# A change to a kernel

A Trainium2 kernel in Tile for eight cores. Each change is traced through the code before it is run; then its result is given, and at the end why.

## The inputs

From the reference program:

~~~python
kernel_name = 'mk_hybrid_d1_jaxref_r8_ff9226'
~~~

The reference program's inputs, by name, type and shape, before any split over the cores:

~~~text
L0_attn_a_x: bfloat16 [1, 1024, 256]
L0_attn_a_norm_w: bfloat16 [256]
L0_attn_a_wq: bfloat16 [2048, 256]
L0_attn_a_wk: bfloat16 [2048, 256]
L0_attn_a_wv: bfloat16 [2048, 256]
L0_attn_a_wo: bfloat16 [256, 2048]
L0_attn_a_qA: bfloat16 [16, 256]
L0_attn_a_qB: bfloat16 [2048, 16]
L0_attn_a_kA: bfloat16 [16, 256]
L0_attn_a_kB: bfloat16 [2048, 16]
L0_attn_a_vA: bfloat16 [16, 256]
L0_attn_a_vB: bfloat16 [2048, 16]
L0_attn_a_oA: bfloat16 [16, 2048]
L0_attn_a_oB: bfloat16 [256, 16]
L0_attn_b_Wq: bfloat16 [256, 2048]
L0_attn_b_Wk: bfloat16 [256, 512]
L0_attn_b_Wv: bfloat16 [256, 512]
L0_attn_b_Wo: bfloat16 [2048, 256]
L0_ffn_gate_w: bfloat16 [16, 256]
L0_ffn_w_gate: bfloat16 [16, 176, 256]
L0_ffn_w_up: bfloat16 [16, 176, 256]
L0_ffn_w_down: bfloat16 [16, 256, 176]
L0_ffn_sw_gate: bfloat16 [352, 256]
L0_ffn_sw_up: bfloat16 [352, 256]
L0_ffn_sw_down: bfloat16 [256, 352]
~~~

## The kernel

This version passes the check below. Parts that the changes do not touch are left out, as marked.

~~~python
import numpy as np
import ml_dtypes
import concourse.bass as bass
from concourse import mybir
from concourse.masks import make_identity
BF = mybir.dt.bfloat16
F32 = mybir.dt.float32
I32 = mybir.dt.int32
AF = mybir.ActivationFunctionType
ALU = mybir.AluOpType
AX = mybir.AxisListType
CORES = ("core_a", "core_b", "hbm")
NEG = -1.0e30
NORM_A = 64.0
NORM_B = 512.0
ALL = [list(range(8))]
def input_shard_spec():
    rows = (CORES, None)
    cols = (None, CORES)
    return {
        "L0_attn_a_x": (None, CORES, None),
        "L0_attn_a_wq": rows, "L0_attn_a_wk": rows, "L0_attn_a_wv": rows,
# ... lines 23 to 29 left out
def _rope(n, half):
    theta = 1.0 / 10000.0 ** (np.arange(half, dtype=np.float32) / half)
    f = np.arange(n, dtype=np.float32)[None, :] * theta[:, None]
    return np.cos(f), np.sin(f)
def _tables():
    bf = ml_dtypes.bfloat16
# ... lines 36 to 50 left out
    misc = np.concatenate([m_a, m_a, mt_a, mt_a, m_b, mt_b, mt_b], 1)
    return rope_a.astype(bf), np.concatenate([cos_b, sin_b], 1).astype(bf), misc.astype(bf)
def kernel(tc, ins, outs):
    nc = tc.nc
    pid = nc.sync.partition_id()
    g_ = {k.replace("L0_", ""): v for k, v in ins.items()}
    rope_a_np, rope_b_np, misc_np = _tables()
    rope_a_d = nc.inline_tensor(rope_a_np, name="rope_a_tab")
# ... lines 59 to 61 left out
    with tc.sbuf_pool(name="const", bufs=1) as cp, tc.sbuf_pool(name="work", bufs=2) as wp, tc.manual_schedule(engines=order):
        early = tc.sbuf_pool(name="early", bufs=1)
        ep = early.__enter__()
        warm = cp.tile([128, 2], F32, name="warm")
        nc.vector.memset(warm[:], 0.0)
        nc.scalar.activation(warm[0:1, 0:1], warm[0:1, 1:2], AF.Exp)
        A3 = ep.tile([128, 4, 256], BF, name="A3")
        nc.vector.memset(A3[:], 0.0)
        BT = ep.tile([128, 4, 2, 128], BF, name="BT")
        nc.vector.memset(BT[:], 0.0)
        ld = nc.sync.dma_start
        x_own = cp.tile([128, 256], BF, name="x_own")
        ld(out=x_own[:], in_=g_["attn_a_x"][0, :, :])
        w3 = cp.tile([128, 3, 2, 256], BF, name="w3")
        B3 = ep.tile([128, 4, 2, 16], BF, name="B3")
        nw = cp.tile([128, 2], BF, name="nw")
        rope_a = ep.tile([128, 2, 1024], BF, name="rope_a")
# ... lines 79 to 87 left out
        wo_n = cp.tile([128, 2, 256], BF, name="wo_n")
# ... lines 89 to 93 left out
        def load_gu(n):
            t = ep.tile([128, 3, 256], BF, name=f"n_{n}")
            src = g_[f"ffn_w_{n}"][:, :, :].rearrange("e i h -> (e i) h")
            ld(out=t[:, 0:2, :], in_=src[0:256, :].rearrange("(c p) h -> p c h", p=128))
            ld(out=t[0:96, 2, :], in_=src[256:352, :])
            ld(out=t[96:128, 2, :], in_=g_[f"ffn_sw_{n}"][bass.ds(pid * 32, 32), :])
            gn[n] = t
        misc = cp.tile([128, 1152], BF, name="misc")
        mask_a = misc[:, 0:384]
        maskT_a = misc[:, 384:768]
        mask_b = misc[:, 768:896]
        load_gu("gate")
        ld(out=rope_a[:, :, 512:1024], in_=rope_src[:, :, 512:1024])
        load_gu("up")
        ld(out=maskT_a, in_=misc_d[:, 384:768])
        dn = ep.tile([128, 2, 384], BF, name="dn")
# ... lines 110 to 112 left out
        for n in ("gate", "up"):
            r = cp.tile([96, 256], BF, name=f"r_{n}")
            ld(out=r[:], in_=g_[f"ffn_sw_{n}"][256:352, :])
            grem[n] = r
        drem = cp.tile([128, 2, 96], BF, name="drem")
        ld(out=drem[:], in_=g_["ffn_sw_down"][:, 256:352].rearrange("(c p) i -> p c i", p=128))
        gw_n = cp.tile([16, 256], BF, name="gw_n")
# ... lines 120 to 122 left out
        wqb = cp.tile([128, 2, 4, 64], BF, name="wqb")
        ld(out=wqb[:], in_=g_["attn_b_Wq"][:, :].rearrange("(c p) (h j) -> p c h j", p=128, h=4))
        wkb = cp.tile([128, 2, 64], BF, name="wkb")
        ld(out=wkb[:], in_=g_["attn_b_Wk"][:, :].rearrange("(c p) j -> p c j", p=128))
        wvb = cp.tile([128, 2, 64], BF, name="wvb")
        ld(out=wvb[:], in_=g_["attn_b_Wv"][:, :].rearrange("(c p) j -> p c j", p=128))
        rope_b = cp.tile([128, 2, 1024], BF, name="rope_b")
        wob = cp.tile([128, 16, 256], BF, name="wob")
        mhalf = cp.tile([128, 2], F32, name="mhalf")
        nc.gpsimd.memset(mhalf[:], -0.5)
        ident = cp.tile([128, 128], BF, name="ident")
        make_identity(nc, ident[:])
        ones = cp.tile([128, 128], BF, name="ones")
        nc.gpsimd.memset(ones[:], 1.0)
        def stats(x):
            st = wp.tile([128, 6], F32, tag="st", name="st")
            nc.vector.bn_stats(st[:], x)
            mv = wp.tile([128, 2], F32, tag="mv", name="mv")
            nc.vector.bn_aggr(mv[:], st[:])
            return mv
        def rstd(mv):
            ve = wp.tile([128, 1], F32, tag="ve", name="ve")
            nc.vector.tensor_scalar(ve[:], mv[:, 1:2], 1e-5, None, op0=ALU.add)
            r = wp.tile([128, 1], F32, tag="r", name="r")
            nc.gpsimd.tensor_tensor(r[:], ve[:], mhalf[:, 0:1], op=ALU.pow)
            return r
        def gather(dst, src, pat, kind, **kw):
            with tc.collective(replica_groups=ALL, shared_outs=[dst[:]], sems=1, **kw) as cc:
                inc = cc.remote_dma_broadcast_einops(dst[:], src[:], remote_sem=cc.sems[0], **{kind: pat})
                cc.wait_inc(cc.sems[0], inc, acquire=[dst[:]])
        def heat(pp, tag, n, bufs):
            p = pp.tile([128, 512], F32, tag=tag, name="heat", bufs=bufs)
            for _ in range(n):
                nc.tensor.matmul(p[:], ident[:], w3[:, 1, :, :], start=True, stop=True)
        def last_pool():
            return next(i for i in reversed(nc.cur_bb.bb.instructions) if i.engine == mybir.EngineType.Pool)
        def open_y(pp, base):
            y = pp.tile([128, 256], F32, tag="w", name="y")
            nc.tensor.matmul(y[:], ident_f[:], base[:], start=True, stop=False)
            return y
        woT = cp.tile([128, 8, 2, 256], BF, name="woT")
        GT = cp.tile([128, 8, 2, 384], BF, name="GT")
        UT = cp.tile([128, 8, 2, 384], BF, name="UT")
        DT = cp.tile([128, 8, 3, 256], BF, name="DT")
        gwT = cp.tile([128, 2, 16], F32, name="gwT")
        dremT = cp.tile([96, 256], BF, name="dremT")
        rT = {n: cp.tile([128, 2, 96], BF, name=f"rT_{n}") for n in ("gate", "up")}
        osend = cp.tile([128, 8, 2, 128], BF, name="osend")
        orecv = cp.tile([128, 8, 2, 128], BF, name="orecv")
        xres = cp.tile([128, 256], F32, name="xres")
        py = tc.psum_pool(name="py", bufs=1)
        yp = py.__enter__()
        with tc.psum_pool(name="p1", bufs=1) as pp:
            def ps(shape, tag, dt=F32, bufs=1):
                return (yp if tag == "w" else pp).tile(shape, dt, tag=tag, name=tag, bufs=bufs)
            def b_transposed(i, tag, bufs=1):
                pb = ps([16, 2, 128], tag, BF, bufs)
                for c in range(2):
                    nc.tensor.transpose(pb[:, c, :], B3[:, i, c, :], ident[:])
                nc.scalar.activation(BT[0:16, i, :, :], pb[:], AF.Copy, scale=1.0 / 16)
            def fold(dst, w_nat, i, scale, tag, eng):
                p = ps([128, 2, 256], tag, bufs=2)
                for oc in range(2):
                    for rc in range(2):
                        o = p[:, oc, rc * 128:(rc + 1) * 128]
                        nc.tensor.matmul(o, w_nat[:, rc, oc * 128:(oc + 1) * 128], ident[:], start=True, stop=False)
                        nc.tensor.matmul(o, A3[:, i, oc * 128:(oc + 1) * 128], BT[:, i, rc, :], start=False, stop=True)
                if eng is nc.vector:
                    nc.vector.tensor_scalar(dst, p[:], scale, None, op0=ALU.mult)
                else:
                    nc.scalar.activation(dst, p[:], AF.Copy, scale=scale)
            b_transposed(1, "w")
            nwf = cp.tile([128, 2], F32, name="nwf")
# ... lines 196 to 198 left out
            vv = wp.tile([128, 2], F32, tag="vv", name="vv")
            nc.vector.tensor_scalar(vv[:, 0:1], mv[:, 1:2], 1.0 + 1e-6, 1e-11, op0=ALU.mult, op1=ALU.add)
            nc.vector.tensor_scalar(vv[:, 1:2], mv[:, 1:2], 1e-5, None, op0=ALU.add)
            rs = wp.tile([128, 2], F32, tag="rs", name="rs")
            nc.gpsimd.tensor_tensor(rs[:], vv[:], mhalf[:], op=ALU.pow)
            h_own = wp.tile([128, 256], BF, tag="h_own", name="h_own")
            nc.vector.tensor_scalar(h_own[:], x_own[:], mv[:, 0:1], rs[:, 0:1], op0=ALU.subtract, op1=ALU.mult)
            pt = ps([128, 2, 128], "pt", BF)
            for c in range(2):
                nc.tensor.transpose(pt[:, c, :], h_own[:, c * 128:(c + 1) * 128], ident[:])
            hT_own = cp.tile([128, 2, 128], BF, name="hT_own")
            for c in range(2):
                nc.vector.tensor_scalar(hT_own[:, c, :], pt[:, c, :], nwf[:, c:c + 1], None, op0=ALU.mult)
            hT = cp.tile([128, 8, 2, 128], BF, name="hT")
            gather(hT, hT_own, "R p c f -> S p R c f", "repeat")
            xhat = wp.tile([128, 256], F32, tag="xhat", name="xhat")
            nc.vector.tensor_scalar(xhat[:], x_own[:], mv[:, 0:1], rs[:, 1:2], op0=ALU.subtract, op1=ALU.mult)
            nc.vector.tensor_tensor(xres[:], xhat[:], x_own[:], op=ALU.add)
            one_c = cp.tile([128, 1], F32, name="one_c")
            nc.gpsimd.memset(one_c[:], 1.0)
            va = ep.tile([128, 8, 2, 130], BF, name="va")
            nc.gpsimd.memset(va[:, :, :, 128:129], 1.0)
            vb = cp.tile([128, 8, 66], BF, name="vb")
            nc.gpsimd.memset(vb[:, :, 64:65], 1.0)
            ident2 = cp.tile([128, 192], BF, name="ident2")
            nc.gpsimd.tensor_copy(ident2[:, 0:128], ident[:])
            nc.gpsimd.tensor_copy(ident2[:, 128:192], ident[:, 0:64])
            ident_f = cp.tile([128, 128], F32, name="ident_f")
            nc.gpsimd.tensor_copy(ident_f[:], ident[:])
            wT = ep.tile([128, 3, 2, 256], BF, name="wT")
            fold(wT[:, 1, :, :], w3[:, 1, :, :], 1, 128.0 ** -0.25, "pj", nc.scalar)
            fold(wT[:, 0, :, :], w3[:, 0, :, :], 0, 128.0 ** -0.25, "pj", nc.vector)
            woT_own = cp.tile([128, 2, 256], BF, name="woT_own")
            b_transposed(2, "o", 2)
            heat(pp, "st", 2, 2)
            KT = ep.tile([128, 2, 1024], BF, name="KT")
            QT = ep.tile([128, 2, 1024], BF, name="QT")
            raws = {}
            sqs = {}
            pool_last = []
            pT_bufs = [ep.tile([128, 2, 256], BF, name=f"pT{i}") for i in range(3)]
            for one in pT_bufs:
                nc.gpsimd.memset(one[:, :, 192:256], 0.0)
            def proj(i, h, g):
                p = ps([128, 512], "pj", bufs=2)
                for dc in range(2):
                    nc.tensor.matmul(p[:], wT[:, i, dc, h * 128:(h + 1) * 128], hT[:, 4 * g:4 * g + 4, dc, :], start=(dc == 0), stop=(dc == 1))
                raw = ep.tile([128, 512], BF, tag="raw", name="raw", bufs=8)
                nc.scalar.copy(raw[:], p[:])
                raws[i, h, g] = raw
                if g or h:
                    t1 = wp.tile([128, 512], BF, tag="t1", name="t1", bufs=6)
                    pool_last.append(nc.gpsimd.tensor_tensor(t1[:], raw[:], rope_a[:, 0, g * 512:(g + 1) * 512], op=ALU.mult))
                    t1s[i, h, g] = t1
            t1s = {}
            t2s = {}
            def rot_m(i, h, g):
                raw, ts = raws[i, h, g], slice(g * 512, (g + 1) * 512)
                t2 = t2s[i, h, g] = wp.tile([128, 512], BF, tag="t2", name="t2", bufs=4)
                if (i, h, g) not in t1s:
                    t1s[i, h, g] = wp.tile([128, 512], BF, tag="t1", name="t1", bufs=6)
                    nc.vector.tensor_tensor(t1s[i, h, g][:], raw[:], rope_a[:, 0, ts], op=ALU.mult)
                nc.vector.tensor_tensor(t2[0:64, :], raw[64:128, :], rope_a[64:128, 1, ts], op=ALU.mult)
                nc.vector.tensor_tensor(t2[64:128, :], raw[0:64, :], rope_a[0:64, 1, ts], op=ALU.mult)
            def rot_a(i, h, g):
                nc.vector.tensor_tensor((QT, KT)[i][:, h, g * 512:(g + 1) * 512], t1s[i, h, g][:], t2s[i, h, g][:], op=ALU.add)
            def square(i, h, g, eng):
                sq = ep.tile([128, 512], BF, tag="sq", name="sq", bufs=8)
                raw = raws[i, h, g]
                if eng is nc.scalar:
                    nc.scalar.activation(sq[:], raw[:], AF.Square)
                else:
                    eng.tensor_tensor(sq[:], raw[:], raw[:], op=ALU.mult)
                sqs[i, h, g] = sq
            def v_proj(t):
                p = ps([128, 256], "pj", bufs=2)
                for dc in range(2):
                    nc.tensor.matmul(p[:], hT[:, t, dc, :], wT[:, 2, dc, :], start=(dc == 0), stop=(dc == 1))
                nc.scalar.copy(va[:, t, :, 0:128], p[:].rearrange("p (h d) -> p h d", h=2))
            wsh = {}
            def prep_gu(n, c):
                if c == 0:
                    wsh[n] = cp.tile([128, 2, 384], BF, name=f"sh_{n}")
                p = ps([128, 3, 128], "w", BF)
                for b in range(3):
                    nc.tensor.transpose(p[:, b, :], gn[n][:, b, c * 128:(c + 1) * 128], ident[:])
                nc.scalar.copy(wsh[n][:, c, :], p[:].rearrange("p a b -> p (a b)"))
            dsh = cp.tile([128, 3, 256], BF, name="dsh")
            def prep_d(b):
                p = ps([128, 2, 128], "pj", BF, 2)
                for c in range(2):
                    nc.tensor.transpose(p[:, c, :], dn[:, c, b * 128:(b + 1) * 128], ident[:])
                nc.scalar.copy(dsh[:, b, :], p[:].rearrange("p a b -> p (a b)"))
            def prep_r(n):
                p = ps([128, 2, 96], "pj", BF, 2)
                for c in range(2):
                    nc.tensor.transpose(p[:, c, :], grem[n][:, c * 128:(c + 1) * 128], ident[0:96, 0:96])
                nc.scalar.copy(rT[n][:], p[:])
            def prep_misc():
                p = ps([96, 256], "pj", BF, 2)
                for c in range(2):
                    nc.tensor.transpose(p[:, c * 128:(c + 1) * 128], drem[:, c, :], ident[:])
                nc.scalar.copy(dremT[:], p[:])
                p = ps([128, 2, 16], "pj", BF, 2)
                for c in range(2):
                    nc.tensor.transpose(p[:, c, :], gw_n[:, c * 128:(c + 1) * 128], ident[0:16, 0:16])
                nc.scalar.copy(gwT[:], p[:])
            live = {}
            def score_mms(st, t, last):
                q = slice(t * 128, (t + 1) * 128)
                nc.tensor.matmul(st[:].rearrange("p a b -> p (a b)"), ident[:], maskT_a, start=True, stop=False, skip_group_check=True)
                for h in range(2):
                    nc.tensor.matmul(st[:, h, 0:128], KT[:, h, q], QT[:, h, q], start=False, stop=last, skip_group_check=True)
                    if t:
                        nc.tensor.matmul(st[:, h, 128:192], KT[:, h, (t - 1) * 128:t * 128], QT[:, h, t * 128:t * 128 + 64], start=False, stop=last, skip_group_check=True)
            def st_s(t):
                st = ps([128, 2, 192], "st", bufs=2)
                score_mms(st, t, True)
                pT = pT_bufs[t % 3]
                nc.scalar.activation(pT[:, :, 0:192], st[:], AF.Exp)
                live[t] = pT
            def st_c(t):
                pT = live[t]
                o = ps([128, 2, 130], "o", bufs=2)
                for h in range(2):
                    nc.tensor.matmul(o[:, h, 0:129], pT[:, h, 0:128], va[:, t, h, 0:129], start=True, stop=(t == 0))
                    if t:
                        nc.tensor.matmul(o[:, h, 0:129], pT[:, h, 128:256], va[:, t - 1, h, 0:129], start=False, stop=True)
                rc = wp.tile([128, 2], F32, tag="rc", name="rc")
                nc.vector.reciprocal(rc[:], o[:, :, 128])
                live[t] = (o, rc)
            def st_n(t):
                o, rc = live[t]
                on = wp.tile([128, 2, 128], BF, tag="on", name="on", bufs=3)
                nc.vector.tensor_tensor(on[:], o[:, :, 0:128], rc[:].unsqueeze(2).to_broadcast([128, 2, 128]), op=ALU.mult)
                live[t] = on
            def st_d(t, eng=None):
                on = live[t]
                pt = ps([128, 2, 128], "pt", BF)
                for h in range(2):
                    nc.tensor.transpose(pt[:, h, :], on[:, h, :], ident[:])
                if eng is nc.vector:
                    nc.vector.tensor_copy(osend[:, t, :, :], pt[:])
                else:
                    nc.scalar.copy(osend[:, t, :, :], pt[:])
            wq2 = cp.tile([128, 2, 4, 128], BF, name="wq2")
            wk2 = cp.tile([128, 2, 128], BF, name="wk2")
            def norms():
                nmp = ps([128, 8, 4], "st", bufs=2)
                for g in range(2):
                    for i, h in HEADS:
                        for t in range(4):
                            nc.tensor.matmul(nmp[:, 4 * g + t, 2 * i + h:2 * i + h + 1], sqs[i, h, g][:, t * 128:(t + 1) * 128], ones[:, 0:1], start=True, stop=True, skip_group_check=True)
                nmax = wp.tile([128, 1], F32, tag="nmax", name="nmax")
                nc.vector.reduce_max(nmax[:], nmp[:].rearrange("p a b -> p (a b)"), axis=AX.X)
                viol = wp.tile([128, 1], BF, tag="viol", name="viol")
                nc.vector.tensor_scalar(viol[:], nmax[:], NORM_A, None, op0=ALU.is_gt)
                return viol
            HEADS = ((1, 0), (0, 0), (1, 1), (0, 1))
            K0, Q0, K1, Q1 = HEADS
            def spread(items, stream):
                with tc.collective(replica_groups=ALL, shared_outs=[d[:] for d, _ in items], sems=len(items), stream=stream) as cc:
                    for k, (dst, src) in enumerate(items):
                        inc = cc.remote_dma_broadcast_einops(dst[:], src[:], remote_sem=cc.sems[k], repeat="R p c f -> S p R c f")
                        cc.wait_inc(cc.sems[k], inc, acquire=[dst[:]])
            proj(*K0, 0)
            proj(*Q0, 0)
            rot_m(*K0, 0)
            proj(*K1, 0)
            rot_m(*Q0, 0)
            rot_a(*K0, 0)
            proj(*Q1, 0)
            fold(wT[:, 2, :, :], w3[:, 2, :, :], 2, 1.0, "st", nc.scalar)
            prep_gu("gate", 0)
            rot_m(*K1, 0)
            rot_a(*Q0, 0)
            proj(*K0, 1)
            prep_gu("gate", 1)
            rot_m(*Q1, 0)
            rot_a(*K1, 0)
            proj(*Q0, 1)
            v_proj(0)
            rot_m(*K0, 1)
            rot_a(*Q1, 0)
            proj(*K1, 1)
            st_s(0)
            v_proj(1)
            rot_m(*Q0, 1)
            rot_a(*K0, 1)
            square(*Q1, 0, nc.vector)
            square(*K0, 1, nc.vector)
            proj(*Q1, 1)
            st_s(1)
            v_proj(2)
            st_c(0)
            st_n(0)
            b_transposed(3, "o", 2)
            fold(woT_own[:], wo_n, 3, 1.0, "pj", nc.scalar)
            rot_m(*K1, 1)
            rot_a(*Q0, 1)
            square(*Q0, 1, nc.vector)
            st_s(2)
            v_proj(3)
            st_c(1)
            st_n(1)
            prep_gu("up", 0)
            rot_m(*Q1, 1)
            rot_a(*K1, 1)
            st_s(3)
            st_d(0)
            st_c(2)
            prep_gu("up", 1)
            spread([(GT, wsh["gate"]), (woT, woT_own), (UT, wsh["up"])], "w")
            sent = last_pool()
            with tc.issue_after(pool_last[-1].ins), tc.issue_after(sent):
                for i, h, g in (K0 + (0,), Q0 + (0,), K1 + (0,)):
                    square(i, h, g, nc.gpsimd)
            st_n(2)
            rot_a(*Q1, 1)
            v_proj(4)
            st_d(1)
            v_proj(5)
            st_c(3)
            st_n(3)
            square(*K1, 1, nc.vector)
            square(*Q1, 1, nc.vector)
            st_s(4)
            v_proj(6)
            st_d(2)
            st_s(5)
            v_proj(7)
            st_c(4)
            st_n(4)
            prep_r("gate")
            st_d(3)
            st_s(6)
            st_c(5)
            st_n(5)
            prep_r("up")
            st_d(4)
            st_s(7)
            st_c(6)
            st_n(6)
            prep_misc()
            st_d(5)
            viol = norms()
            st_c(7)
            st_n(7)
            st_d(6)
            pv = ps([1, 1], "st", bufs=2)
            nc.tensor.matmul(pv[:], viol[:], ones[:, 0:1], start=True, stop=True)
            flag = wp.tile([1, 1], I32, tag="flag", name="flag")
            nc.vector.tensor_copy(flag[:], pv[:])
            heat(pp, "pj", 2, 2)
            st_d(7)
            heat(pp, "pj", 1, 2)
            y = open_y(yp, xres)
            fv = nc.values_load(flag[0:1, 0:1], min_val=0, max_val=128)
            def with_max(t, q, k, v, dst):
                lo = 0 if t else 64
                s = ps([128, 2, 192], "st", bufs=2)
                for h in range(2):
                    nc.tensor.matmul(s[:, h, lo:192], ident[:], mask_a[:, h * 192 + lo:(h + 1) * 192], start=True, stop=False)
                    nc.tensor.matmul(s[:, h, lo:192], q[:, h, :], k[:, h, 64 + lo:256], start=False, stop=True)
                nm = wp.tile([128, 2], F32, tag="nm", name="nm")
                nc.vector.tensor_reduce(nm[:], s[:, :, lo:192], axis=AX.X, op=ALU.max, negate=True)
                dg = wp.tile([128, 2, 192], BF, tag="dg", name="dg")
                for h in range(2):
                    nc.vector.tensor_scalar(dg[:, h, :], ident2[:], nm[:, h:h + 1], None, op0=ALU.mult)
                n = 192 if t else 128
                st = ps([128, 2, 192], "st", bufs=2)
                nc.tensor.matmul(st[:].rearrange("p a b -> p (a b)"), ident[:], maskT_a, start=True, stop=False, skip_group_check=True)
                for h in range(2):
                    nc.tensor.matmul(st[:, h, 0:128], k[:, h, 128:256], q[:, h, :], start=False, stop=False, skip_group_check=True)
                    if t:
                        nc.tensor.matmul(st[:, h, 128:192], k[:, h, 0:128], q[:, h, 0:64], start=False, stop=False, skip_group_check=True)
                nc.tensor.matmul(st[:].rearrange("p a b -> p (a b)"), ones[:], dg[:].rearrange("p a b -> p (a b)"), start=False, stop=True, skip_group_check=True)
                pT = pT_bufs[0]
                nc.scalar.activation(pT[:, :, 0:n], st[:, :, 0:n], AF.Exp)
                o = ps([128, 2, 130], "o", bufs=2)
                for h in range(2):
                    nc.tensor.matmul(o[:, h, 0:129], pT[:, h, 0:128], v[:, 1, h, 0:129], start=True, stop=(t == 0))
                    if t:
                        nc.tensor.matmul(o[:, h, 0:129], pT[:, h, 128:256], v[:, 0, h, 0:129], start=False, stop=True)
                rc = wp.tile([128, 2], F32, tag="rc", name="rc")
                nc.vector.reciprocal(rc[:], o[:, :, 128])
                live["f"] = (o, rc)
                st_n("f")
                pt = ps([128, 2, 128], "pt", BF)
                for h in range(2):
                    nc.tensor.transpose(pt[:, h, :], live["f"][:, h, :], ident[:])
                nc.scalar.copy(dst, pt[:])
            with tc.If(fv > 0):
                def window(first, last, q0, v0):
                    q = ep.tile([128, 2, 128], BF, name="fq")
                    k = ep.tile([128, 2, 256], BF, name="fk")
                    v = ep.tile([128, 2, 2, 130], BF, name="fv")
                    nc.vector.tensor_copy(q[:], q0)
                    nc.vector.tensor_copy(k[:, :, 256 - last:256], first)
                    nc.vector.tensor_copy(v[:, 2 - last // 128:2, :, 0:129], v0)
                    return q, k, v
                with_max(0, *window(KT[:, :, 0:128], 128, QT[:, :, 0:128], va[:, 0:1, :, 0:129]), osend[:, 0, :, :])
                with tc.For_i(1, 8, 1) as i:
                    q, k, v = window(KT[:, :, bass.ds(i * 128 - 128, 256)], 256, QT[:, :, bass.ds(i * 128, 128)], va[:, bass.ds(i - 1, 2), :, 0:129])
                    with_max(1, q, k, v, osend[:, bass.ds(i, 1), :, :].rearrange("p a c f -> p (a c) f"))
            for b in range(3):
                prep_d(b)
                if b < 2:
                    heat(pp, "pj", 1, 2)
        early.__exit__(None, None, None)
        late = tc.sbuf_pool(name="late", bufs=1)
        lp = late.__enter__()
        def out_proj(y, o_all, w_all):
            for r in range(16):
                nc.tensor.matmul(y[:], o_all[:, r // 2, r % 2, :], w_all(r), start=False, stop=(r == 15))
        def ffn(pp, y, after_stats=None):
# ... lines 515 to 517 left out
            for c in range(2):
                xc = wp.tile([128, 128], F32, tag="fxc", name="fxc")
                nc.vector.tensor_scalar(xc[:], y[:, c * 128:(c + 1) * 128], mv[:, 0:1], None, op0=ALU.subtract)
                pt = pp.tile([128, 128], F32, tag="hT", name="xT", bufs=2)
                nc.tensor.transpose(pt[:], xc[:], ident_f[:])
                xb.append(wp.tile([128, 128], BF, tag="fxb", name="fxb"))
# ... lines 524 to 528 left out
            for c in range(2):
                xf.append(wp.tile([128, 128], F32, tag="fxf", name="fxf"))
                nc.vector.tensor_copy(xf[c][:], xT[c][:])
            live = {}
            def gate(k):
                n = 96 if k == 0 else 384
                g = pp.tile([128, 512], F32, tag="g", name="g", bufs=2)
                for dc in range(2):
                    nc.tensor.matmul(g[:, 0:n], xb[dc][:], rT["gate"][:, dc, :] if k == 0 else GT[:, k - 1, dc, :], start=(dc == 0), stop=(dc == 1))
                live["g", k] = g
            def up(k):
                n = 96 if k == 0 else 384
                u = pp.tile([128, 512], F32, tag="u", name="u", bufs=3)
                for dc in range(2):
                    nc.tensor.matmul(u[:, 0:n], xb[dc][:], rT["up"][:, dc, :] if k == 0 else UT[:, k - 1, dc, :], start=(dc == 0), stop=(dc == 1))
                live["u", k] = u
            def silu(k):
                n = 96 if k == 0 else 384
                sg = wp.tile([128, 384], BF, tag="sg", name="sg", bufs=6)
                nc.scalar.activation(sg[:, 0:n], live["g", k][:, 0:n], AF.Silu, scale=r[:])
                live["s", k] = sg
            def hold_u(k):
                us = wp.tile([128, 384], BF, tag="us", name="us", bufs=3)
                nc.scalar.copy(us[:], live["u", k][:, 0:384])
                live["u", k] = us
            def mul_t(k):
                u, sg = live["u", k], live["s", k]
                h = wp.tile([128, 384], BF, tag="h", name="h", bufs=3)
                if k == 0:
                    nc.vector.scalar_tensor_tensor(h[:, 0:96], sg[:, 0:96], r[:], u[:, 0:96], op0=ALU.mult, op1=ALU.mult)
                else:
                    R = k - 1
# ... lines 561 to 563 left out
                p = pp.tile([128, 3, 128], BF, tag="hT", name="hT", bufs=2)
                for b in range(nb):
                    nc.tensor.transpose(p[0:m, b, :], h[:, b * 128:b * 128 + m], ident[:])
                ht = wp.tile([128, 3, 128], BF, tag="ht", name="ht", bufs=3)
                nc.scalar.copy(ht[0:m, 0:nb, :], p[0:m, 0:nb, :])
                live["h", k] = ht
            def down(k):
                ht = live["h", k]
                if k == 0:
                    nc.tensor.matmul(y[:], ht[0:96, 0, :], dremT[:], start=False, stop=True, skip_group_check=True)
                else:
                    for b in range(3):
                        nc.tensor.matmul(y[:], ht[:, b, :], DT[:, k - 1, b, :], start=False, stop=False, skip_group_check=True)
            gate(1)
            lg = pp.tile([128, 16], F32, tag="hT", name="lg", bufs=2)
            for c in range(2):
                nc.tensor.matmul(lg[:], xf[c][:], gwT[:, c, :], start=(c == 0), stop=(c == 1))
            lgs = wp.tile([128, 16], F32, tag="lgs", name="lgs")
            nc.vector.tensor_copy(lgs[:], lg[:])
            lg = lgs
            up(1)
            gate(2)
            up(2)
            rh = wp.tile([128, 2], F32, tag="rh", name="rh")
            nc.vector.tensor_scalar(rh[:, 0:1], r[:], 0.5, None, op0=ALU.mult)
            m8 = wp.tile([128, 8], F32, tag="m8", name="m8")
            nc.vector.max(m8[:], lg[:])
            nmx = wp.tile([128, 1], F32, tag="nmx", name="nmx")
# ... lines 592 to 594 left out
            th = wp.tile([128, 16], F32, tag="th", name="th")
            nc.scalar.activation(th[:], lg[:], AF.Tanh, bias=nmx[:], scale=rh[:, 0:1])
            silu(2)
            hold_u(2)
            gate(3)
            silu(3)
            up(3)
            hold_u(3)
            for k in (4, 5):
                gate(k)
                silu(k)
                up(k)
            nc.vector.memset(m8[:, 4:8], 3.0e38)
            rep = wp.tile([128, 16], F32, tag="rep", name="rep")
            nc.vector.match_replace(rep[:], m8[:], lg[:], -3.0e38)
            sel = wp.tile([128, 16], F32, tag="sel", name="sel")
            nc.vector.tensor_tensor(sel[:], rep[:], lg[:], op=ALU.not_equal)
            den = wp.tile([128, 16], F32, tag="den", name="den")
            nc.vector.tensor_scalar(den[:], th[:], -1.0, 1.0, op0=ALU.mult, op1=ALU.add)
            es = wp.tile([128, 16], F32, tag="es", name="es")
            nc.vector.scalar_tensor_tensor(es[:], th[:], 1.0, sel[:], op0=ALU.add, op1=ALU.mult)
            nc.vector.reciprocal(den[:], den[:])
            sume = wp.tile([128, 1], F32, tag="sume", name="sume")
            nc.vector.scalar_tensor_tensor(es[:], es[:], 1.0, den[:], op0=ALU.mult, op1=ALU.mult, accum_out=sume[:])
            rsum = wp.tile([128, 1], F32, tag="rsum", name="rsum")
            nc.vector.reciprocal(rsum[:], sume[:])
            cw = wp.tile([128, 16], F32, tag="cw", name="cw")
            nc.vector.tensor_scalar(cw[:], es[:], rsum[:], r[:], op0=ALU.mult, op1=ALU.mult)
            for x in (1, "6", 2, -1, 3, -2, 4, "7", -3, 5, "8", -4, 6, "0", -5, 7, -6, 8, -7, "m", -8, "d"):
# ... lines 624 to 627 left out
                elif isinstance(x, str):
                    gate(int(x))
                    silu(int(x))
                    up(int(x))
                elif x > 0:
                    mul_t(x)
                else:
                    down(-x)
            return live["h", 0]
        with tc.psum_pool(name="p2", bufs=1) as pp:
            gather(orecv, osend, "R p S c f -> S p R c f", "rearrange")
            nc.scalar.activation(warm[0:1, 0:1], osend[0:1, 7, 1, 0:1], AF.Silu)
            with tc.issue_after(last_pool()):
                spread([(DT, dsh)], "d")
                nc.gpsimd.tensor_copy(wk2[:, :, 0:64], wkb[:])
                nc.gpsimd.tensor_copy(wk2[:, :, 64:96], wkb[:, :, 32:64])
                nc.gpsimd.tensor_copy(wk2[:, :, 96:128], wkb[:, :, 0:32])
                nc.gpsimd.tensor_copy(wq2[:, :, :, 0:64], wqb[:])
                nc.gpsimd.tensor_copy(wq2[:, :, :, 64:96], wqb[:, :, :, 32:64])
                nc.gpsimd.tensor_copy(wq2[:, :, :, 96:128], wqb[:, :, :, 0:32])
            out_proj(y, orecv, lambda r: woT[:, r // 2, r % 2, :])
            def fetch_b(x):
                nc.vector.tensor_copy(rope_b[0:1, 0, 0:1], x[0:1, 0:1])
                nc.vector.tensor_copy(wob[0:1, 0, 0:1], x[0:1, 0:1])
# ... lines 652 to 654 left out
            rope_k = lp.tile([128, 1024], BF, name="rope_k")
            nc.gpsimd.tensor_copy(rope_k[0:64, :], rope_b[0:64, 0, :])
            nc.gpsimd.tensor_copy(rope_k[64:128, :], rope_b[64:128, 1, :])
            nc.scalar.activation(warm[0:1, 1:2], last[0:1, 0, 0:1], AF.Exp)
            heat(pp, "g", 6, 2)
            mv = stats(y[:])
            r = rstd(mv)
            xn = wp.tile([128, 256], BF, tag="bxn", name="bxn")
            nc.vector.tensor_scalar(xn[:], y[:], mv[:, 0:1], r[:], op0=ALU.subtract, op1=ALU.mult)
            pt = pp.tile([128, 2, 128], BF, tag="hT", name="bxT", bufs=2)
            for c in range(2):
                nc.tensor.transpose(pt[:, c, :], xn[:, c * 128:(c + 1) * 128], ident[:])
            bT_own = cp.tile([128, 2, 128], BF, name="bT_own")
            nc.vector.tensor_copy(bT_own[:], pt[:])
            x2 = cp.tile([128, 256], F32, name="x2")
# ... lines 670 to 674 left out
        Kb = lp.tile([128, 1024], BF, name="Kb")
        Qs = lp.tile([128, 8, 4, 128], BF, name="Qs")
        sq_k = lp.tile([128, 1024], BF, name="sq_k")
        sq_q = lp.tile([128, 8, 4, 128], BF, name="sq_q")
        osend2, orecv2 = osend, orecv
        ORDER = [7, 6, 0, 5, 1, 4, 3, 2]
        with tc.psum_pool(name="p3", bufs=1) as pp:
            def k_mm(t0, nt, p):
                n = nt * 128
                for dc in range(2):
                    nc.tensor.matmul(p, wk2[:, dc, :], bT[:, t0:t0 + nt, dc, :], start=(dc == 0), stop=(dc == 1))
                return p
            def k_raw(nt, p):
                n = nt * 128
                raw = wp.tile([128, 512], BF, tag="raw2", name="raw2", bufs=2)
                nc.scalar.copy(raw[:, 0:n], p)
                return raw[:, 0:n]
            def k_mul(t0, nt, p):
                n = nt * 128
                tt = wp.tile([128, 512], BF, tag="t2", name="tk", bufs=4)
                nc.vector.tensor_tensor(tt[:, 0:n], p, rope_k[:, t0 * 128:t0 * 128 + n], op=ALU.mult)
                return tt
            def k_add(t0, nt, tt):
                ts, n = slice(t0 * 128, (t0 + nt) * 128), nt * 128
                for d in range(2):
                    nc.vector.tensor_tensor(Kb[64 * d:64 * d + 64, ts], tt[0:64, 0:n], tt[64:128, 0:n], op=ALU.add)
            def q_mm(t):
                p = pp.tile([128, 4, 128], F32, tag="pj", name="qq", bufs=2)
                for h in range(4):
                    for dc in range(2):
                        nc.tensor.matmul(p[:, h, :], wq2[:, dc, h, :], bT[:, t, dc, :], start=(dc == 0), stop=(dc == 1))
                return p
            def q_mul(t, p):
                nc.vector.tensor_tensor(Qs[:, t, :, :], p[:], rope_k[:, t * 128:(t + 1) * 128].unsqueeze(1).to_broadcast([128, 4, 128]), op=ALU.mult)
            def q_tile(t):
                q_mul(t, q_mm(t))
            def v_mm(t0, nt):
                p = pp.tile([128, 4, 64], F32, tag="pj", name="pj", bufs=2)
                for t in range(nt):
                    for dc in range(2):
                        nc.tensor.matmul(p[:, t, :], bT[:, t0 + t, dc, :], wvb[:, dc, :], start=(dc == 0), stop=(dc == 1))
                nc.scalar.copy(vb[:, t0:t0 + nt, 0:64], p[:, 0:nt, :])
            def square_k():
                nc.vector.tensor_tensor(sq_k[:], Kb[:], Kb[:], op=ALU.mult)
            def square_q(t):
                nc.vector.tensor_tensor(sq_q[:, t, :, :], Qs[:, t, :, :], Qs[:, t, :, :], op=ALU.mult)
            def chunks(t):
                if t == 7:
                    return [[0, 1], [2, 3], [7, 6], [5, 4]]
                kbs = list(range(t, -1, -1))
                return [kbs[i:i + 2] for i in range(0, t + 1, 2)]
            def score(t, kbs, bias=None):
                st = pp.tile([128, 2, 512], F32, tag="stb", name="stb", bufs=2)
                n = len(kbs)
                q = Qs[:, t, :, :].rearrange("p h q -> p (h q)")
                for j, kb in enumerate(kbs):
                    nc.tensor.matmul(st[:, j, :], Kb[:, kb * 128:(kb + 1) * 128], q, start=True, stop=(bias is None))
                    if bias is not None:
                        nc.tensor.matmul(st[:, j, :], ones[:], bias[:].rearrange("p a b -> p (a b)"), start=False, stop=True)
                pT = wp.tile([128, 2, 512], BF, tag="pTb", name="pTb", bufs=4)
                nc.scalar.activation(pT[:, 0:n, :], st[:, 0:n, :], AF.Exp, scale=0.125)
                if kbs[0] == t:
                    d = pT[:, 0, :].rearrange("p (h q) -> p h q", h=4)
                    nc.gpsimd.affine_select(out=d, in_=d, pattern=[[0, 4], [1, 128]], compare_op=ALU.is_ge, fill=0.0, base=0, channel_multiplier=-1)
                return pT
            acc = {}
            def open_o(t):
                bank = pp.tile([128, 512], F32, tag="o", name="o", bufs=2)
                acc[t] = bank[:, 0:264].rearrange("p (h d) -> p h d", h=4), bank[:, 264:392].bitcast(BF).rearrange("p (c q) -> p c q", c=2)
                return acc[t][0]
            def values(t, kbs, pT):
                flat = [kb for c in chunks(t) for kb in c]
                o = open_o(t) if kbs[0] == flat[0] else acc[t][0]
                for j, kb in enumerate(kbs):
                    for h in range(4):
                        nc.tensor.matmul(o[:, h, 0:65], pT[:, j, h * 128:(h + 1) * 128], vb[:, kb, 0:65], start=(kb == flat[0] and h == 0), stop=(kb == flat[-1]), skip_group_check=True)
            def finish_o(t):
                o = acc[t][0]
                rc = wp.tile([128, 4], F32, tag="rcb", name="rcb")
                nc.vector.reciprocal(rc[:], o[:, :, 64])
                on = wp.tile([128, 4, 64], BF, tag="onb", name="onb")
                nc.vector.tensor_tensor(on[:], o[:, :, 0:64], rc[:].unsqueeze(2).to_broadcast([128, 4, 64]), op=ALU.mult)
                return on
            def send_o(t, on, dst=None):
                pt = pp.tile([128, 2, 128], BF, tag="pj", name="oT", bufs=2)
                for c in range(2):
                    nc.tensor.transpose(pt[:, c, :], on[:, 2 * c:2 * c + 2, :].rearrange("p a b -> p (a b)"), ident[:])
                nc.vector.tensor_copy(osend2[:, t, :, :] if dst is None else dst, pt[:])
            nmp = {}
            def norms_k():
                nmp["p"] = pp.tile([128, 8, 5], F32, tag="pj", name="nmb", bufs=2)
                for t in range(8):
                    nc.tensor.matmul(nmp["p"][:, t, 4:5], sq_k[:, t * 128:(t + 1) * 128], ones[:, 0:1], start=True, stop=True, skip_group_check=True)
            def norms_q(ts):
                for t in ts:
                    for h in range(4):
                        nc.tensor.matmul(nmp["p"][:, t, h:h + 1], sq_q[:, t, h, :], ones[:, 0:1], start=True, stop=True, skip_group_check=True)
            def norms_b():
                nmax = wp.tile([128, 1], F32, tag="nmax", name="nmax")
                nc.vector.reduce_max(nmax[:], nmp["p"][:].rearrange("p a b -> p (a b)"), axis=AX.X)
                viol = wp.tile([128, 1], BF, tag="viol", name="viol")
                nc.vector.tensor_scalar(viol[:], nmax[:], NORM_B, None, op0=ALU.is_gt)
                nmp["v"] = viol
            def flag_b():
                pv = pp.tile([1, 1], F32, tag="pj", name="pv", bufs=2)
                nc.tensor.matmul(pv[:], nmp["v"][:], ones[:, 0:1], start=True, stop=True)
                flag = wp.tile([1, 1], I32, tag="flag", name="flag")
                nc.vector.tensor_copy(flag[:], pv[:])
                nmp["f"] = flag
            todo = [(t, kbs) for t in ORDER for kbs in chunks(t)]
            todo[-3], todo[-2] = todo[-2], todo[-3]
            extra = {}
            def at(i, f):
                extra.setdefault(i, []).append(f)
            bank = lambda: pp.tile([128, 512], F32, tag="pj", name="pj", bufs=2)
            pk = pp.tile([128, 2, 512], F32, tag="stb", name="pk", bufs=2)
# ... lines 791 to 817 left out
            def drain_one():
                t, kbs, pT = pend.pop(0)
                values(t, kbs, pT)
                if kbs == chunks(t)[-1]:
                    fin.append((i, t, finish_o(t)))
            fv2 = None
            for i, (t, kbs) in enumerate(todo):
# ... lines 825 to 833 left out
                if i == len(todo) - 1:
                    fv2 = nc.values_load(nmp["f"][0:1, 0:1], min_val=0, max_val=128)
            while pend:
                drain_one()
# ... lines 838 to 840 left out
            with tc.If(fv2 > 0):
                late_r = lp.tile([128, 1920], BF, name="late_r")
                late_c = lp.tile([128, 1920], BF, name="late_c")
                for m, pattern, base, mult in ((late_r, -1, 896, 1), (late_c, 1, -896, -1)):
                    nc.gpsimd.memset(m[:], 0.0)
                    nc.gpsimd.affine_select(out=m[:], in_=m[:], pattern=[[pattern, 1920]], compare_op=ALU.is_ge, fill=NEG, base=base, channel_multiplier=mult)
                with tc.For_i(0, 8, 1) as i:
                    qt = lp.tile([128, 4, 128], BF, name="qt")
                    nc.vector.tensor_copy(qt[:], Qs[:, bass.ds(i, 1), :, :].rearrange("p a h q -> p (a h) q"))
                    row = lp.tile([128, 2, 512], BF, name="row")
                    nc.vector.tensor_copy(row[:].rearrange("p a b -> p (a b)"), late_r[:, bass.ds(896 - i * 128, 1024)])
                    col = lp.tile([128, 8, 128], BF, name="col")
                    nc.vector.tensor_copy(col[:].rearrange("p a b -> p (a b)"), late_c[:, bass.ds(i * 128, 1024)])
                    nm = wp.tile([128, 4], F32, tag="nmb", name="nmb")
                    for x in range(4):
                        s = pp.tile([128, 2, 512], F32, tag="stb", name="stb", bufs=2)
                        for k in range(2):
                            nc.tensor.matmul(s[:, k, :], qt[:, x, :], Kb[:, k * 512:(k + 1) * 512], start=True, stop=False)
                            nc.tensor.matmul(s[:, k, :], ident[:], row[:, k, :], start=False, stop=True)
                        nc.vector.tensor_reduce(nm[:, x:x + 1], s[:].rearrange("p a b -> p (a b)"), axis=AX.X, op=ALU.max, negate=True)
                    dg = wp.tile([128, 4, 128], BF, tag="dgb", name="dgb")
                    for x in range(4):
                        nc.vector.tensor_scalar(dg[:, x, :], ident[:], nm[:, x:x + 1], None, op0=ALU.mult)
                    o = open_o("f")
                    for c in range(4):
                        st = pp.tile([128, 2, 512], F32, tag="stb", name="stb", bufs=2)
                        for j in range(2):
                            m = 2 * c + j
                            kb = 7 - m
                            nc.tensor.matmul(st[:, j, :], Kb[:, kb * 128:(kb + 1) * 128], qt[:].rearrange("p h q -> p (h q)"), start=True, stop=False)
                            nc.tensor.matmul(st[:, j, :], ones[:], dg[:].rearrange("p h q -> p (h q)"), start=False, stop=False)
                            nc.tensor.matmul(st[:, j, :], ident[:], col[:, m, :].unsqueeze(1).to_broadcast([128, 4, 128]), start=False, stop=True)
                        pT = wp.tile([128, 2, 512], BF, tag="pTb", name="pTb", bufs=4)
                        nc.scalar.activation(pT[:], st[:], AF.Exp, scale=0.125)
                        for j in range(2):
                            kb = 7 - 2 * c - j
                            for h in range(4):
                                nc.tensor.matmul(o[:, h, 0:65], pT[:, j, h * 128:(h + 1) * 128], vb[:, kb, 0:65], start=(kb == 7 and h == 0), stop=(kb == 0), skip_group_check=True)
                    send_o("f", finish_o("f"), osend2[:, bass.ds(i, 1), :, :].rearrange("p a c f -> p (a c) f"))
        with tc.psum_pool(name="p4", bufs=1) as pp:
# ... lines 881 to 886 left out
            x4 = cp.tile([128, 256], BF, name="x4")
            nc.vector.tensor_copy(x4[:], y[:])
            parts = ((0, 32), (32, 64), (64, 96), (96, 128))
            every = [lp.tile([b - a, 8, 256], BF, name=f"every{a}") for a, b in parts]
            with tc.collective(replica_groups=ALL, shared_outs=[e[:] for e in every], sems=len(parts)) as cc:
                for c, (a, b) in enumerate(parts):
                    inc = cc.remote_dma_broadcast_einops(every[c][:], x4[a:b, :], remote_sem=cc.sems[c], repeat="R p f -> S p R f")
# ... lines 894 to 899 left out
~~~

## The check

Each version is built for the chip and then run in the instruction-level simulator with its race detector on. The run must end, and the outputs must be finite and agree with the reference within bounds. A version can fail by a data race, a semaphore race, a deadlock, NaN or inf, wrong values, a read of memory that it has not written, or a refusal by the build. The simulator fills memory that was never written with NaN and refuses most reads of bytes that still belong to an earlier tile. Tile gives a tile its slot at its first write; tiles of one tag take their slots in the order in which the code first writes them, while other ready work may be reordered; a deadlock over slots is found when the kernel is built.

## Change 1, to the kernel above

~~~diff
--- before.py
+++ after.py
@@ -343,17 +343,10 @@
                     nc.scalar.copy(osend[:, t, :, :], pt[:])
             wq2 = cp.tile([128, 2, 4, 128], BF, name="wq2")
             wk2 = cp.tile([128, 2, 128], BF, name="wk2")
-            def norms():
-                nmp = ps([128, 8, 4], "st", bufs=2)
-                for g in range(2):
-                    for i, h in HEADS:
-                        for t in range(4):
-                            nc.tensor.matmul(nmp[:, 4 * g + t, 2 * i + h:2 * i + h + 1], sqs[i, h, g][:, t * 128:(t + 1) * 128], ones[:, 0:1], start=True, stop=True, skip_group_check=True)
-                nmax = wp.tile([128, 1], F32, tag="nmax", name="nmax")
-                nc.vector.reduce_max(nmax[:], nmp[:].rearrange("p a b -> p (a b)"), axis=AX.X)
-                viol = wp.tile([128, 1], BF, tag="viol", name="viol")
-                nc.vector.tensor_scalar(viol[:], nmax[:], NORM_A, None, op0=ALU.is_gt)
-                return viol
+            nmp = ps([128, 8, 4], "nm")
+            def norm(i, h, g):
+                for t in range(4):
+                    nc.tensor.matmul(nmp[:, 4 * g + t, 2 * i + h:2 * i + h + 1], sqs[i, h, g][:, t * 128:(t + 1) * 128], ones[:, 0:1], start=True, stop=True, skip_group_check=True)
             HEADS = ((1, 0), (0, 0), (1, 1), (0, 1))
             K0, Q0, K1, Q1 = HEADS
             def spread(items, stream):
@@ -397,6 +390,8 @@
             rot_m(*K1, 1)
             rot_a(*Q0, 1)
             square(*Q0, 1, nc.vector)
+            norm(*K0, 1)
+            norm(*Q1, 0)
             st_s(2)
             v_proj(3)
             st_c(1)
@@ -404,17 +399,22 @@
             prep_gu("up", 0)
             rot_m(*Q1, 1)
             rot_a(*K1, 1)
+            rot_a(*Q1, 1)
             st_s(3)
             st_d(0)
             st_c(2)
             prep_gu("up", 1)
-            spread([(GT, wsh["gate"]), (woT, woT_own), (UT, wsh["up"])], "w")
-            sent = last_pool()
-            with tc.issue_after(pool_last[-1].ins), tc.issue_after(sent):
-                for i, h, g in (K0 + (0,), Q0 + (0,), K1 + (0,)):
-                    square(i, h, g, nc.gpsimd)
+            spread([(GT, wsh["gate"])], "w")
+            with tc.issue_after(pool_last[-1].ins):
+                square(*K0, 0, nc.gpsimd)
+            with tc.issue_after(last_pool()):
+                spread([(woT, woT_own)], "w")
+            with tc.issue_after(last_pool()):
+                square(*Q0, 0, nc.gpsimd)
+                square(*K1, 0, nc.gpsimd)
+            with tc.issue_after(last_pool()):
+                spread([(UT, wsh["up"])], "w")
             st_n(2)
-            rot_a(*Q1, 1)
             v_proj(4)
             st_d(1)
             v_proj(5)
@@ -430,18 +430,27 @@
             st_c(4)
             st_n(4)
             prep_r("gate")
+            norm(*K0, 0)
+            norm(*Q0, 1)
             st_d(3)
             st_s(6)
             st_c(5)
             st_n(5)
             prep_r("up")
+            norm(*Q0, 0)
+            norm(*K1, 0)
             st_d(4)
             st_s(7)
             st_c(6)
             st_n(6)
+            norm(*K1, 1)
+            norm(*Q1, 1)
+            nmax = wp.tile([128, 1], F32, tag="nmax", name="nmax")
+            nc.vector.reduce_max(nmax[:], nmp[:].rearrange("p a b -> p (a b)"), axis=AX.X)
+            viol = wp.tile([128, 1], BF, tag="viol", name="viol")
+            nc.vector.tensor_scalar(viol[:], nmax[:], NORM_A, None, op0=ALU.is_gt)
             prep_misc()
             st_d(5)
-            viol = norms()
             st_c(7)
             st_n(7)
             st_d(6)
~~~

### Trace

1. The hunks in order:
 - Hunk 1 removes `norms()`, whose tile was `ps([128, 8, 4], "st", bufs=2)`. It adds `nmp = ps([128, 8, 4], "nm")`, a new PSUM tag with one buffer in pool `p1`, and `norm(i, h, g)`, which issues four one-column matmuls.
 - Hunk 2 adds `norm(*K0, 1)` and `norm(*Q1, 0)` before `st_s(2)`.
 - Hunk 3 moves `rot_a(*Q1, 1)` ahead of `st_s(3)`. It also splits the three-item `spread` into three calls with one item each on stream "w", with the Pool squares between them under `issue_after`.
 - Hunk 4 adds the other six `norm` calls, moves the `nmax`/`viol` lines ahead of `prep_misc()`, and drops `viol = norms()`.

2. Coverage of the norm columns. The calls are K0/1, Q1/0, K0/0, Q0/1, Q0/0, K1/0, K1/1 and Q1/1. With K0=(1,0), Q0=(0,0), K1=(1,1) and Q1=(0,1), that is four heads times two groups, eight calls. Each call writes four columns, so 32 in all. First trip: `norm(*K0, 1)` has i=1, h=0, g=1 and writes `nmp[:, 4..7, 2]`. Middle: `norm(*Q0, 1)` writes `nmp[:, 4..7, 0]`. Last: `norm(*Q1, 1)` has i=0, h=1 and writes `nmp[:, 4..7, 1]`. The 8×4 tile holds 32 columns, so `reduce_max` over it reads no unwritten element.

3. Is each `sqs` entry assigned before its use? The lines `square(*Q1, 0, nc.vector)` and `square(*K0, 1, nc.vector)` stand before `proj(*Q1, 1)`, ahead of hunk 2. `square(*Q0, 1, nc.vector)` stands directly before hunk 2. K0/0, Q0/0 and K1/0 are squared on Pool in hunk 3, and K1/1 and Q1/1 before `st_s(4)`. All eight precede their `norm` in program order. Tag `sq` has `bufs=8` for eight tiles, so no slot is reused and the new Pool order forces no eviction.

4. Does `start=True` on each column damage the others in the bank? The Trainium skill's PSUM page says that such a matmul clears the written-bits over the whole 2 KiB bank, not the data. Every norm column is one complete matmul with `start=True, stop=True`, so nothing later accumulates onto a cleared bit. If "nm" has a bank to itself, spreading these matmuls out in time disturbs no score group either. The values are safe on that condition, which makes the location of that bank the next thing to settle.

5. Which PSUM banks are already in use when `p1` is open? The pool `py` is entered first (`yp = py.__enter__()`) and stays open, because `y = open_y(yp, xres)` places the residual there and `out_proj(y, ...)` uses it in the following pool. Tag by tag, each PSUM slot padded to one bank of 2048 bytes:
 - "w" in `yp`: `[128, 256]` F32 for `y` is 1024 bytes, `[128, 3, 128]` BF in `prep_gu` is 768 bytes. One buffer, 1 bank.
 - "pj": `ps([128, 512], "pj", bufs=2)` F32 is 2048 bytes. 2 banks.
 - "st": `heat(pp, "st", 2, 2)` is 2048 bytes, and the scores `[128, 2, 192]` F32 are 1536 bytes. 2 banks.
 - "o": `ps([128, 2, 130], "o", bufs=2)` F32 is 1040 bytes. 2 banks.
 - "pt": `ps([128, 2, 128], "pt", BF)` is 512 bytes, default `bufs=1`. 1 bank.
 The sum is 1 + 2 + 2 + 2 + 1 = 8 banks, or 16384 bytes per partition. That is all of PSUM: eight banks of 2 KiB, as the Trainium skill's PSUM page gives it.

6. What does "nm" add? The helper is `(yp if tag == "w" else pp).tile(shape, dt, tag=tag, name=tag, bufs=bufs)`. Tag "nm" goes to `pp`, which is `p1`, with shape `[128, 8, 4]` F32, 128 bytes padded to one bank. The total becomes 9 banks, or 18432 bytes against 16384. The removed `norms()` used tag "st", which stays at two slots because `score_mms`, `heat` and `pv` still need it, so the removal gives nothing back.

7. Could the 128 bytes lie in the unused part of the "pt" or "o" bank? Without `offset=`, a tag owns its own slots and slots are shared only within a tag; two live PSUM tiles never share a bank. The other pools agree with that count: `p2` has "g" 2, "u" 3 and "hT" 2, seven banks beside the one for `y`, eight in all. In `p3`, "stb" takes two slots of `[128, 2, 512]` F32, four banks, plus "pj" 2 and "o" 2, again eight. There `open_o` packs its output and a second view by hand into one `[128, 512]` tile, which is how a sub-bank share is made in this code. No such packing exists for "nm".

8. Could lifetimes save it, since a slot is given only at the first write? The first write to `nmp` is in `norm(*K0, 1)` before `st_s(2)`, and the last read is `reduce_max` after `norm(*Q1, 1)`. Between them `st_s(3)` to `st_s(7)` use "st", `st_c` uses "o", `st_d` uses "pt", `v_proj` uses "pj" and `prep_gu("up", 0)` uses "w". All five older tags are therefore in use during the life of `nmp`. A late slot does not remove the ninth bank, since the pool must hold the slots of its tags together.

9. The moved `rot_a(*Q1, 1)` reads `t1s[0, 1, 1]`, written in `proj(*Q1, 1)`, and `t2s[0, 1, 1]`, written by `rot_m(*Q1, 1)` two lines above its new place. It writes `QT[:, 1, 512:1024]`, whose first reader is `st_s(4)`, later. That move closes.

10. The split spreads. Each call has `sems=len(items)` = 1 and `stream="w"`, and waits on its own `cc.sems[0]`. The sources `wsh["gate"]`, `woT_own` and `wsh["up"]` are all written before the first call. `last_pool()` finds the newest Pool instruction, so the Pool order runs GT, woT, two squares, UT, with the K0/0 square held only behind `pool_last[-1]`. How the builder treats three collectives on one stream is not printed here; nothing in these lines forms a wait cycle.

11. The moved statistics: `viol` is written before `prep_misc()` and read at `nc.tensor.matmul(pv[:], viol[:], ones[:, 0:1], ...)` afterwards, under the same name. `reduce_max` takes one PSUM input on the Vector engine and writes SBUF, which is legal.

12. Weighing. The norm arithmetic, `sqs` order, moved rotation and moved flag show no fault, and the split collectives leave a small residue that the printed lines do not settle. The "nm" tag is certain on every schedule: nine banks are requested where eight exist, all from printed lines. It would be met at build time, before any race or wrong value could be. The forecast is a refusal by the build for lack of PSUM space.

Verdict before the run: the build refuses it (chance of passing: 4 in 100).

### Result

The version was refused by the build.

~~~text
ValueError: Not enough space for pool "p1" with 16 kb per partition, max_allocated=0 in MemoryType.PSUM. There was 7 banks left
Pool allocated at kernel.py:206
~~~

## Trying a fix

Step 6 found this: tag "nm" is the eighth bank of pool "p1", whose four older tags need seven, and the message's 7 banks left are what "w" leaves. A repair must reuse a bank; "w" is idle between `prep_gu("up", 1)` and `open_y`.

~~~diff
--- before.py
+++ after.py
@@ -344,5 +344,4 @@
             wq2 = cp.tile([128, 2, 4, 128], BF, name="wq2")
             wk2 = cp.tile([128, 2, 128], BF, name="wk2")
-            nmp = ps([128, 8, 4], "nm")
             def norm(i, h, g):
                 for t in range(4):
@@ -391,6 +390,4 @@
             rot_a(*Q0, 1)
             square(*Q0, 1, nc.vector)
-            norm(*K0, 1)
-            norm(*Q1, 0)
             st_s(2)
             v_proj(3)
@@ -421,4 +418,7 @@
             st_c(3)
             st_n(3)
+            nmp = ps([128, 8, 4], "w")
+            norm(*K0, 1)
+            norm(*Q1, 0)
             square(*K1, 1, nc.vector)
             square(*Q1, 1, nc.vector)
~~~

Pool "p1" falls back to seven banks and "w" keeps one, eight in all. The "w" slot passes from `prep_gu("up", 1)` to `nmp`, then to `y` after `reduce_max`; no printed line writes another "w" tile between them, so no slot cycle forms. All eight `norm` calls remain, still spread out. The residual risk is a fault the build refusal hid, chiefly in the three collectives on stream "w" or their Pool order. Chance of passing: 82 in 100.

The patched version passed the check.

The pass confirms that the bank count of `p1` was the fault. The patch cures it for the check, with no order added beyond the slot that `nmp` shares with "w". It gives up the early place of two `norm` calls, which now follow `st_n(3)` instead of preceding `st_s(2)`. No hunk was run alone, and the patched version was not run on a chip.

## Why change 1 failed

The rule that decides the case is that every PSUM slot takes at least one whole bank, whatever the size of its tile, and that all PSUM pools open together share eight. It comes from the eight-bank size on the Trainium skill's PSUM page, the padding to a bank and the message. Before the change the norm tile only borrowed a slot of "st" inside `norms()`, so it asked for no bank of its own.

On a chip. The build refuses this version, so no program exists and nothing reaches a chip.

The trace in hindsight. Steps 5 and 6 decided it, and the bank count in them holds. Step 10 is inexact in two places, neither of which bears on the refusal. Here `cc.wait_inc` runs no wait of its own: it declares the count that the semaphore will gain, and this core's later reads and writes of the acquired buffer wait for it. At the woT `spread` the newest Pool instruction is the K0/0 square, so `issue_after(last_pool())` puts woT behind that square, and no `issue_after` line puts it behind GT. Step 10 left open how three collectives on stream "w" are handled; the patched version keeps the three single-item spreads and passes, so they caused no failure in the simulator. The column coverage in step 2 and the moved `rot_a(*Q1, 1)` in step 9 also stand in the patched version, though two `norm` calls are later there. The trace named no second fault.

To carry over. When a change gives a PSUM tile a tag of its own, count at least one bank per slot, however small the tile, and more for a tile over 2 KiB, over the tags of its pool and of every PSUM pool still open, and check whether the removed tile had a tag of its own or only borrowed a slot.
